# A change to a kernel

A Trainium2 kernel in raw Bass. Each change is traced through the code before it is run; then its result is given, and at the end why.

## The inputs

The reference program's inputs, by name, type and shape:

~~~text
L0_attn_x: float32 [16, 512, 128]
L0_attn_Wq: float32 [16, 64, 128]
L0_attn_bq: float32 [16, 64]
L0_attn_Wk: float32 [16, 64, 128]
L0_attn_bk: float32 [16, 64]
L0_attn_Wv: float32 [16, 64, 128]
L0_attn_bv: float32 [16, 64]
L0_attn_proj: float32 [1024, 128]
L0_ffn_W: float32 [128, 128]
L0_ffn_Wp: float32 [32, 128]
L0_ffn_bp: float32 [32]
L0_ffn_sim: float32 [32, 4]
L0_ffn_temp: float32 [1]
L0_ffn_Wd0: float32 [1, 128]
L0_ffn_Wu0: float32 [128, 1]
L0_ffn_Wd1: float32 [2, 128]
L0_ffn_Wu1: float32 [128, 2]
L0_ffn_Wd2: float32 [4, 128]
L0_ffn_Wu2: float32 [128, 4]
L0_ffn_Wd3: float32 [8, 128]
L0_ffn_Wu3: float32 [128, 8]
~~~

## The kernel

This version passes the check below. Parts that the changes do not touch are left out, as marked.

~~~python
from contextlib import ExitStack
import concourse.bass as bass
from concourse import mybir
F32 = mybir.dt.float32
F32R = mybir.dt.float32r
ALU = mybir.AluOpType
ACT = mybir.ActivationFunctionType
AX_X = mybir.AxisListType.X
P = 128
NBATCH, S, E = 16, 512, 128
H, DH = 16, 64
NPAIR = H // 2
NBLK = S // P
# ... lines 14 to 16 left out
PROJ = 32
PARTS, PART = 3, NEXP * RMAX
GATED = PARTS * PART
NRD = PROJ + PART
# ... lines 21 to 28 left out
OCT = 8
# ... lines 30 to 32 left out
ROWS = S // H
HALF = OCT * ROWS
# ... lines 35 to 38 left out
NROT = 4
# ... lines 40 to 47 left out
V_STEPS = (29, 30, 2, 6, 10, 14, 18, 22)
for _n, _s in enumerate(V_STEPS):
    JOBS[_s] = ("v", _n)
AHEAD = (25, 27, 28, 29, 30, 31)
FIRST_X, FIRST_Q, FIRST_K = 25, 27, 28
# ... lines 53 to 56 left out
HI_KINDS = ("q", "k", "xt")
STEP_ROUTER, STEP_GATED = 1, 17
STEP_EVAC, STEP_BASE, STEP_OUT, STEP_FINAL, STEP_LORA = 20, 24, 21, 21, 24
STEPS_STATS, STEP_AGGR, STEP_VAR = (5, 9), 17, 17
STEP_RSTD, STEP_CENTRE, STEP_SCALE = 18, 19, 21
# ... lines 62 to 67 stand in the diff
def evacuated(s):
    if s % NBLK == 1:
        return [s - 1, s]
    return [] if (s - 1) % NBLK == 1 else [s - 1]
def count_jobs(s, kinds=None):
    jobs = [j for j in JOBS if bank_of(j) == bank_of(s) and (kinds is None or JOBS[j][0] in kinds)]
    return len([j for j in jobs if j in AHEAD]) + len([j for j in jobs if j <= s]), len(jobs)
class Counts:
    def __init__(self, eng, b):
        self.eng, self.b, self.base = eng, b, {}
    def at(self, per_batch, k):
        if isinstance(self.b, int):
            return self.b * per_batch + k
        if per_batch not in self.base:
            self.base[per_batch] = self.eng.snap(self.b * per_batch)
        return self.base[per_batch] + k if k else self.base[per_batch]
    def fixed(self, value):
        if not isinstance(value, int):
            self.eng.compute_val(value)
        return value
# ... lines 88 to 93 left out
    def pair(self, p):
        return self.at(NPAIR, p + 1)
# ... lines 96 to 101 left out
    def job(self, s, back=0):
        n, per_batch = count_jobs(s)
        return self.at(per_batch, n - back * per_batch)
    def hi(self, s, back=0):
        n, per_batch = count_jobs(s, HI_KINDS)
        return self.at(per_batch, n - back * per_batch)
# ... lines 108 to 121 left out
def build(nc, x, Wq, bq, Wk, bk, Wv, bv, proj, W, Wp, bp, sim, temp, Wd, Wu, out):
    with ExitStack() as ctx:
# ... lines 124 to 127 left out
        def sem(name):
            return ctx.enter_context(nc.semaphore(name))
# ... lines 130 to 132 left out
        outp = psum("outp")
# ... lines 134 to 137 left out
        proj_hi = sb("proj_hi", [P, NPAIR, E], F32R)
        proj_lo = sb("proj_lo", [P, NPAIR, E], F32R)
# ... lines 140 to 145 left out
        wut = sb("wut", [P, E], F32R)
        bvt = sb("bvt", [P, P])
# ... lines 148 to 169 left out
        xt = sb("xt", [P, S])
        xt_hi = sb("xt_hi", [P, S], F32R)
        xt_lo = sb("xt_lo", [P, S], F32R)
# ... lines 173 to 175 left out
        osb = sb("osb", [P, NBLK, E])
# ... lines 177 to 185 left out
        den = sb("den", [P, NROT, 2])
        rden = sb("rden", [P, NROT, 2])
# ... lines 188 to 199 stand in the diff
        unorm = sb("unorm", [P, 3, NBLK])
        uprod = sb("uprod", [P, NBLK, NEXP, PROJ])
        lg = sb("lg", [P, 9, NBLK, NEXP])
        row = sb("row", [P, 5, NBLK])
# ... lines 204 to 206 left out
        gated_t = sb("gated_t", [P, S], F32R)
        w_loaded = [sem(f"w_loaded{n}") for n in range(3)]
# ... lines 209 to 214 stand in the diff
        sim_loaded = sem("sim_loaded")
        small_loaded = sem("small_loaded")
# ... lines 217 to 230 left out
        small_ready = sem("small_ready")
# ... lines 232 to 240 left out
        xn_ready = sem("xn_ready")
# ... lines 242 to 249 left out
        z_hi_ready = sem("z_hi_ready")
        z_ready = sem("z_ready")
        o_ready = sem("o_ready")
        y_copied = sem("y_copied")
# ... lines 254 to 261 left out
        job_hi = [sem(f"job_hi{n}") for n in range(2)]
        job_done = [sem(f"job_done{n}") for n in range(2)]
# ... lines 264 to 271 left out
        r_chain = sem("r_chain")
# ... lines 273 to 284 left out
        def _(sp):
# ... lines 286 to 326 left out
            def batch(b):
                c = Counts(sp, b)
                first, last = b == 0 if isinstance(b, int) else False, b is last_batch
                if not last:
                    sp.wait_ge(xn_ready, c.at(1, 1))
                    sp.dma_start(xin[:], rows(x, b + 1)).then_inc(xin_loaded, 16)
# ... lines 333 to 335 left out
                if not first:
                    sp.wait_ge(final_ready, c.at(1, 0))
                    sp.dma_start(rows(out, b - 1), osb[:]).then_inc(out_stored, 16)
                for s in MOVED_STEPS:
                    if s >= STEP_FINAL and not (last and s in AHEAD):
                        move(c, s)
                    if s == STEP_XRES:
                        if not first:
                            sp.wait_ge(out_stored, c.at(16, 0))
                        sp.dma_start(xres[:], rows(x, b)).then_inc(xres_loaded, 16)
            last_batch = NBATCH - 1
            setup = Counts(sp, -1)
            sp.wait_ge(job_done[bank_of(FIRST_Q)], setup.job(FIRST_Q))
            for h in range(2):
# ... lines 350 to 356 stand in the diff
            batch(0)
            for b in range(1, last_batch):
                batch(b)
            batch(last_batch)
            for o in range(NOCT):
                blocks = slice(NBLK // NOCT * o, NBLK // NOCT * (o + 1))
                sp.wait_ge(final_ready, NBATCH + o)
                sp.dma_start(tok(out[last_batch])[:, blocks, :], osb[:, blocks, :]).then_inc(out_stored, 16)
            sp.wait_ge(out_stored, 16 * (NBATCH + 1))
        @block.gpsimd
        def _(pool):
# ... lines 368 to 414 left out
            def pad_low_keys(c, s, setup=False):
                n = JOBS[s][1]
                made = c.fixed(c.job(s))
# ... lines 418 to 420 left out
                pool.wait_ge(job_done[bank_of(s)], made)
# ... lines 422 to 424 left out
                pool.wait_ge(low_padded, c.values(n + (NPAIR if s in AHEAD else 0), 1))
            setup = Counts(pool, -1)
            pool.wait_ge(job_hi[bank_of(FIRST_Q)], setup.hi(FIRST_Q))
# ... lines 428 to 430 left out
            pool.wait_ge(job_hi[bank_of(FIRST_K)], setup.hi(FIRST_K))
# ... lines 432 to 434 left out
            pad_low_keys(setup, KEY_AHEAD, setup=True)
# ... lines 436 to 439 left out
                pool.wait_ge(simnorm_ready, 1)
            sim_root()
# ... lines 442 to 453 stand in the diff
                    part = prob[:, s % NROT, h, 0:width(s)]
                    scale = rden[:, s % NROT, h:h + 1].to_broadcast([P, width(s)])
                    nc.gpsimd.tensor_tensor(part, part, scale, ALU.mult).then_inc(pn_ready, 1)
            def batch(b, last):
                c = Counts(pool, b)
                for s in range(UNITS):
                    if s == STEP_UNORM:
                        squared = c.fixed(c.at(1, 1))
# ... lines 462 to 468 left out
                    if s == STEP_PRODUCTS:
                        pool.wait_ge(simn_ready, 1)
                        pool.wait_ge(job_done[bank_of(STEP_ROUTER)], c.job(STEP_ROUTER))
                        nc.gpsimd.tensor_tensor(usq[:], u[:], u[:], ALU.mult)
# ... lines 473 to 483 stand in the diff
                        centre(c)
                    if s == STEP_SCALE and not last:
# ... lines 486 to 491 left out
        def _(act):
            def weights(k):
                n, half, bank = parts[k]
                act.wait_ge(wbank_ready, k + 1)
                nc.scalar.activation(w_hi[n][:, S * half:S * half + S], bank[:], ACT.Copy).then_inc(w_hi_ready, 1)
            def job(c, s, back=0):
                kind, n = JOBS[s]
                bank = bank_of(s)
                if kind not in HI_KINDS and kind != "v":
                    return
                act.wait_ge(job_ready[bank], c.job(s, back))
                if kind == "v":
                    nc.scalar.activation(v_sb[:, n % NBLK, S * (n // NBLK):S * (n // NBLK) + S], jobp[bank][:], ACT.Copy,
                                         scale=INV_SCALE).then_inc(job_done[bank], 1)
                    return
                if kind == "xt":
                    nc.scalar.activation(xt[:], jobp[bank][:], ACT.Copy).then_inc(xt_ready, 1)
                    nc.scalar.activation(by_parity(xq_hi[:]), evens_first(jobp[bank][:]), ACT.Copy).then_inc(xq_hi_ready, 1)
                    nc.scalar.activation(xt_hi[:], jobp[bank][:], ACT.Copy).then_inc(job_hi[bank], 1)
                elif kind == "k":
                    nc.scalar.activation(k_hi[:], jobp[bank][:], ACT.Identity,
                                         bias=bqk[:, NPAIR + n:NPAIR + n + 1]).then_inc(job_hi[bank], 1)
                else:
                    nc.scalar.activation(q_hi[:, n % 2, :], jobp[bank][:], ACT.Identity,
                                         bias=bqk[:, n:n + 1]).then_inc(job_hi[bank], 1)
            def evacuate_z(c, p):
                act.wait_ge(pv_ready, c.values(p, 1))
                if p % OCT_PAIRS == 0:
                    wait(act, o_ready, c.oct(p // OCT_PAIRS - 2))
                nc.scalar.activation(*z_views(p)[0:2], ACT.Copy).then_inc(z_hi_ready, 1)
# ... lines 522 to 524 left out
            def exponentials(c, s):
                for h in range(2):
                    act.wait_ge(sm_ready, c.head(s, h))
                    part = prob[:, s % NROT, h, 0:width(s)]
# ... lines 529 to 531 left out
            def evacuate_pt(c, s):
                act.wait_ge(t_ready, c.head(s, 0))
                i, p = s % NBLK, s // NBLK
                if i == 0:
                    wait(act, pv_ready, c.values(p - 2, 0))
                src = ptp[0][:, 0:width(s)].rearrange("p (j q) -> p j q", q=P)
                nc.scalar.activation(pt[:, p % 2, 0, 0:i + 1, P * i:P * i + P], src, ACT.Copy)\
                    .then_inc(pt_ready[0], 1)
# ... lines 540 to 603 left out
            def evacuate_half(o):
                act.wait_ge(o_ready, c.oct(o - NOCT))
                cols = slice(HALF * o, HALF * (o + 1))
                nc.scalar.activation(y_t[:, cols], outp[:, cols], ACT.Copy).then_inc(y_copied, 1)
            evacuate_pt(c, -3)
# ... lines 609 to 616 stand in the diff
            def statistics(c, half):
                dve.wait_ge(xin_loaded, c.at(16, 32))
                for n in range(2 * half, 2 * half + 2):
                    last = nc.vector.bn_stats(stats[:, n, :], xin[:, n, :])
                if half == 1:
                    last.then_inc(ln_chain, 1)
            def aggregates(c):
                dve.wait_ge(ln_chain, c.at(2, 3))
                nc.vector.memset(eps[:], LN_EPS)
                for n in range(NBLK):
                    last = nc.vector.bn_aggr(meanvar[:, n, :], stats[:, n, :])
                last.then_inc(ln_chain, 1)
# ... lines 629 to 635 stand in the diff
                if kind == "v":
                    return
                if kind == "xt":
                    dve.wait_ge(xt_ready, c.at(1, 2))
# ... lines 640 to 645 stand in the diff
                    dve.wait_ge(job_ready[bank], c.job(s, back))
                if kind == "k":
                    done = nc.vector.scalar_tensor_tensor(
                        out=k_lo[:], in0=src[:], scalar=bqk[:, NPAIR + n:NPAIR + n + 1],
                        in1=k_hi[:].bitcast(F32), op0=ALU.add, op1=ALU.subtract)
                elif kind == "q":
                    done = nc.vector.scalar_tensor_tensor(
                        out=q_lo[:, n % 2, :], in0=src[:], scalar=bqk[:, n:n + 1],
                        in1=q_hi[:, n % 2, :].bitcast(F32), op0=ALU.add, op1=ALU.subtract)
                elif kind == "xt":
                    done = nc.vector.tensor_tensor(xt_lo[:], xt[:], xt_hi[:].bitcast(F32), ALU.subtract)
                elif kind == "router":
                    rd = src[:, 0:NBLK * NRD].rearrange("p (n r) -> p n r", r=NRD)
                    nc.vector.tensor_tensor(u[:], rd[:, :, 0:PROJ],
                                            bp_b[:].unsqueeze(1).to_broadcast([P, NBLK, PROJ]), ALU.add)
                    done = nc.vector.tensor_copy(dn[:], rd[:, :, PROJ:NRD])
                else:
                    done = nc.vector.tensor_copy(gated_t[0:GATED, :], src[0:GATED, :])
                done.then_inc(job_done[bank], 1)
            nc.vector.memset(k_low[:].bitcast(F32), 0.0).then_inc(tiles_set, 1)
            nc.vector.memset(token_heads, 1.0).then_inc(tiles_set, 1)
            before = Counts(dve, -1)
            for half in range(2):
                statistics(before, half)
            aggregates(before)
            variances(before)
            dve.wait_ge(rstd_ready, 1)
# ... lines 673 to 679 stand in the diff
                ins.then_inc(setup_chain, 1)
                dve.wait_ge(setup_chain, links[0])
            def weights(k):
                n, half, bank = parts[k]
                dve.wait_ge(w_hi_ready, k + 1)
                cols = slice(S * half, S * half + S)
                nc.vector.tensor_tensor(w_lo[n][:, cols], bank[:], w_hi[n][:, cols].bitcast(F32),
                                        ALU.subtract).then_inc(w_lo_ready, 1)
# ... lines 688 to 694 stand in the diff
            dve.wait_ge(small_bank_ready, 1)
            nc.vector.tensor_copy(wrd[:], scores[1][:, P:P + NRD]).then_inc(small_ready, 1)
            link(nc.vector.tensor_copy(wt_hi[:], scores[1][:, 0:P]))
            nc.vector.tensor_tensor(wt_lo[:], scores[1][:, 0:P], wt_hi[:].bitcast(F32), ALU.subtract)\
                .then_inc(small_ready, 1)
            nc.vector.tensor_scalar(bvt[:], scores[1][:, 3 * P:4 * P], INV_SCALE, None, ALU.mult).then_inc(small_ready, 1)
# ... lines 701 to 703 left out
            link(nc.vector.tensor_tensor(sim_sq[:], sim_b[:], sim_b[:], ALU.mult))
            nc.vector.tensor_reduce(sim_norm[:, 0, :], sim_sq[:].rearrange("p a b -> p b a"), AX_X, ALU.add)\
                .then_inc(simsq_ready, 1)
            def experts_up():
                dve.wait_ge(small_loaded, 16 * n_small)
                dve.wait_ge(zeroed, 9 + NEXP)
                up = small_in[:, 2, 0:PART]
                nc.vector.tensor_copy(up_parts[:, 0, :], up)
                link(nc.vector.tensor_copy(up_parts[:, 1, :], up))
                nc.vector.tensor_tensor(up_parts[:, 2, :], up, up_parts[:, 0, :].bitcast(F32), ALU.subtract)\
                    .then_inc(up_ready, 1)
            def similar_units():
                dve.wait_ge(simnorm_ready, 1)
                link(nc.vector.tensor_scalar(sim_norm[:, 2, :], sim_norm[:, 1, :], L2_EPS, None, ALU.max))
                link(nc.vector.reciprocal(sim_norm[:, 3, :], sim_norm[:, 2, :]))
                link(nc.vector.tensor_tensor(sim_unit[:], sim_b[:].rearrange("p a b -> p b a"),
                                             sim_norm[:, 3, :].unsqueeze(2).to_broadcast([P, NEXP, PROJ]), ALU.mult))
# ... lines 721 to 734 stand in the diff
            def maximum(c, s, h):
                cols = width(s)
                bank, first_col = place(s, h)
                scored, turned = c.fixed(c.head(s, 1 if s % NBLK == 0 else h)), c.fixed(c.head(s - NROT, h))
# ... lines 739 to 741 left out
                nc.vector.tensor_tensor_reduce(
                    out=prob[:, s % NROT, h, 0:cols], in0=scores[bank][:, first_col:first_col + cols],
                    in1=mask[:, S - cols:S], scale=-INV_SCALE, scalar=HUGE, op0=ALU.add, op1=ALU.min,
                    accum_out=nmax[:, s % NROT, h:h + 1]).then_inc(sm_ready, 1)
            def evacuate_pt(c, s):
                dve.wait_ge(t_ready, c.head(s, 1))
                i, p = s % NBLK, s // NBLK
                if i == 0:
                    wait(dve, pv_ready, c.values(p - 2, 1))
                src = ptp[1][:, 0:width(s)].rearrange("p (j q) -> p j q", q=P)
                nc.vector.tensor_copy(pt[:, p % 2, 1, 0:i + 1, P * i:P * i + P], src).then_inc(pt_ready[1], 1)
            def low_z(c, p):
                dve.wait_ge(z_hi_ready, c.pair(p))
                high, both, low = z_views(p)
                nc.vector.tensor_tensor(low, both, high.bitcast(F32), ALU.subtract).then_inc(z_ready, 1)
            def final(c):
                dve.wait_ge(y_ready, c.at(1, 0))
                dve.wait_ge(xres_loaded, c.at(16, 0))
                nc.vector.tensor_tensor(osb[:].rearrange("p n e -> p (n e)"), jobp[bank_of(STEP_OUT)][:],
                                        xres[:].rearrange("p n e -> p (n e)"), ALU.add).then_inc(final_ready, 1)
            def over_experts(m):
                return m.unsqueeze(2).to_broadcast([P, NBLK, NEXP])
            logits, shifted, exps, shares, chosen, ranked, top, routed = (lg[:, n, :, :] for n in range(1, 9))
            def router_early(c, s):
                if s == STEP_SUMS:
# ... lines 767 to 772 stand in the diff
                    nc.vector.tensor_tensor(logits, lg[:, 0, :, :], over_experts(unorm[:, 2, :]), ALU.mult)\
                        .then_inc(r_chain, 1)
                    dve.wait_ge(r_chain, c.at(R_CHAIN, 2))
                    nc.vector.tensor_reduce(row[:, 0, :], logits, AX_X, ALU.max).then_inc(r_chain, 1)
# ... lines 777 to 788 stand in the diff
                    dve.wait_ge(r_chain, c.at(R_CHAIN, 4))
                    nc.vector.reciprocal(row[:, 2, :], row[:, 1, :]).then_inc(r_chain, 1)
                    dve.wait_ge(r_chain, c.at(R_CHAIN, 5))
                    nc.vector.tensor_tensor(shares, exps, over_experts(row[:, 2, :]), ALU.mult).then_inc(r_chain, 1)
                    dve.wait_ge(r_chain, c.at(R_CHAIN, 6))
                    nc.vector.tensor_reduce(row[:, 3, :], shares, AX_X, ALU.max).then_inc(r_chain, 1)
                    dve.wait_ge(r_chain, c.at(R_CHAIN, 7))
                    nc.vector.tensor_tensor(chosen, shares, over_experts(row[:, 3, :]), ALU.is_ge)\
                        .then_inc(r_chain, 1)
                    dve.wait_ge(r_chain, c.at(R_CHAIN, 8))
                    nc.vector.tensor_tensor(ranked, chosen, ramp[:], ALU.mult).then_inc(r_chain, 1)
                if s == STEP_PARTS:
                    dve.wait_ge(r_chain, c.at(R_CHAIN, 11))
                    nc.vector.tensor_tensor(routed, shares, top, ALU.mult).then_inc(r_chain, 1)
                    dve.wait_ge(r_chain, c.at(R_CHAIN, 12))
                    nc.vector.tensor_tensor(gated[:].rearrange("p n (e r) -> p n e r", r=RMAX),
                                            dn[:].rearrange("p n (e r) -> p n e r", r=RMAX),
                                            routed.unsqueeze(3).to_broadcast([P, NBLK, NEXP, RMAX]), ALU.mult)\
                        .then_inc(r_chain, 1)
                    dve.wait_ge(r_chain, c.at(R_CHAIN, 13))
                    nc.vector.tensor_copy(gated_parts[:, :, 0:PARTS:2, :],
                                          gated[:].unsqueeze(2).to_broadcast([P, NBLK, 2, PART])).then_inc(r_chain, 1)
                    dve.wait_ge(r_chain, c.at(R_CHAIN, 14))
                    nc.vector.tensor_tensor(gated_parts[:, :, 1, :], gated[:],
                                            gated_parts[:, :, 0, :].bitcast(F32), ALU.subtract)\
                        .then_inc(gated_ready, 1)
            def step(c, s, first=False, last=False, tail=False):
# ... lines 816 to 845 left out
                if s == STEP_VAR and not last:
                    variances(c)
            def batch(b, first, last):
                c = Counts(dve, b)
                for s in range(UNITS):
                    step(c, s, first, last)
                    if first and s == 0:
                        weights(3)
# ... lines 854 to 864 stand in the diff
                batch(b, False, False)
            batch(NBATCH - 1, False, True)
            c = Counts(dve, NBATCH)
            def final_half(o):
                dve.wait_ge(y_ready, NBATCH + o)
                dve.wait_ge(xres_loaded, c.at(16, 0))
                cols = slice(HALF * o, HALF * (o + 1))
                nc.vector.tensor_tensor(osb[:].rearrange("p n e -> p (n e)")[:, cols], jobp[o][:, cols],
# ... lines 873 to 883 stand in the diff
            def job(c, s):
                kind, n = JOBS[s]
                bank = bank_of(s)
                dst = jobp[bank]
                if s == STEP_OUT + 2:
                    wait(pe, final_ready, c.at(1, 0))
                wait(pe, job_done[bank], c.job(s) - 1)
                if kind in ("q", "k"):
                    w = 0 if kind == "q" else 1
                    cols = slice(P * n, P * n + P)
                    high, low = (xq_hi, xq_lo) if kind == "q" else (xt_hi, xt_lo)
                    for a, m in ((w_hi, high), (w_hi, low), (w_lo, high)):
                        done = nc.tensor.matmul(dst[:], a[w][:, cols], m[:], start=a is w_hi and m is high,
                                                stop=a is w_lo)
                elif kind == "v":
                    cols, keys = slice(S * (n // NBLK), S * (n // NBLK) + S), slice(P * (n % NBLK), P * (n % NBLK) + P)
                    for a, m in ((xt_hi, w_hi), (xt_hi, w_lo), (xt_lo, w_hi)):
                        done = nc.tensor.matmul(dst[:], a[:, keys], m[2][:, cols], start=a is xt_hi and m is w_hi,
                                                stop=a is xt_lo)
                elif kind == "xt":
                    pe.wait_ge(xn_ready, c.at(1, 2))
                    for i in range(NBLK):
                        done = nc.tensor.transpose(dst[:, P * i:P * i + P], xn[:, i, :], ident[:])
                elif kind == "router":
                    pe.wait_ge(small_ready, 1)
                    for i in range(NBLK):
                        done = nc.tensor.matmul(dst[:, NRD * i:NRD * i + NRD], xt[:, P * i:P * i + P], wrd[:],
                                                start=True, stop=True)
                else:
                    pe.wait_ge(gated_ready, c.at(1, 1))
                    for i in range(NBLK):
                        done = nc.tensor.transpose(dst[0:PARTS * PART, P * i:P * i + P],
                                                   gated_parts[:, i, :, :].rearrange("p a b -> p (a b)").bitcast(F32),
                                                   ident[:])
                done.then_inc(job_ready[bank], 1)
            def weights(k):
                n, half, bank = parts[k]
# ... lines 921 to 923 left out
                for j in range(4):
                    done = nc.tensor.transpose(bank[:, P * j:P * j + P], w_in[n][:, 4 * half + j, :], ident[:])
                done.then_inc(wbank_ready, 1)
# ... lines 927 to 934 stand in the diff
            nc.tensor.transpose(jobp[0][:, 0:2 * NPAIR], bqk_in[:], ident[0:2 * NPAIR, 0:2 * NPAIR])\
                .then_inc(bqk_bank_ready, 1)
# ... lines 937 to 939 left out
            nc.tensor.matmul(jobp[bank_of(FIRST_Q)][:], w_hi[0][:, 0:P], xq_hi[:], start=True, stop=False)
            pe.wait_ge(w_lo_ready, 1)
            nc.tensor.matmul(jobp[bank_of(FIRST_Q)][:], w_lo[0][:, 0:P], xq_hi[:], start=False, stop=False)
            pe.wait_ge(xq_lo_ready, 1)
            nc.tensor.matmul(jobp[bank_of(FIRST_Q)][:], w_hi[0][:, 0:P], xq_lo[:], start=False, stop=True)\
                .then_inc(job_ready[bank_of(FIRST_Q)], 1)
            pe.wait_ge(bqk_ready, 1)
            pe.wait_ge(w_hi_ready, 2)
            pe.wait_ge(job_hi[bank_of(FIRST_X)], setup.hi(FIRST_X))
            nc.tensor.matmul(jobp[bank_of(FIRST_K)][:], w_hi[1][:, 0:P], xt_hi[:], start=True, stop=False)
            pe.wait_ge(job_done[bank_of(FIRST_X)], setup.job(FIRST_X))
            nc.tensor.matmul(jobp[bank_of(FIRST_K)][:], w_hi[1][:, 0:P], xt_lo[:], start=False, stop=False)
            pe.wait_ge(w_lo_ready, 2)
            nc.tensor.matmul(jobp[bank_of(FIRST_K)][:], w_lo[1][:, 0:P], xt_hi[:], start=False, stop=True)\
                .then_inc(job_ready[bank_of(FIRST_K)], 1)
# ... lines 955 to 963 left out
            for s in LATER[:2]:
                job(setup, s)
            pe.wait_ge(small_ready, 3)
            def value_bias():
# ... lines 968 to 977 stand in the diff
                nc.tensor.matmul(scores[0][:, 0:2 * P].rearrange("p (h k) -> p h k", k=P), q_hi[:, p % 2, 0:P],
                                 k_low[:, :, p % 2, 0:P], start=True, stop=False, skip_group_check=True)
# ... lines 980 to 983 left out
            def score(c, s, first):
# ... lines 985 to 999 left out
            def transpose(c, s):
                for h in range(2):
                    pe.wait_ge(pn_ready, c.head(s, h))
                    wait(pe, pt_ready[h], c.unit(s - 1))
                    for j in range(s % NBLK + 1):
                        done = nc.tensor.transpose(ptp[h][:, P * j:P * j + P], prob[:, s % NROT, h, P * j:P * j + P],
                                                   ident[:])
                    done.then_inc(t_ready, 1)
            def values(c, p, h):
                pe.wait_ge(pt_ready[h], c.unit(NBLK * p + NBLK - 1))
                if h == 0:
                    wait(pe, z_ready, c.pair(p - 1))
                if h == 0 and p in (0, NPAIR // 2):
                    for bank in range(2):
                        made = [js for js in V_STEPS[:4] if js not in AHEAD] if p == 0 else V_STEPS[4:]
                        made = [js for js in made if bank_of(js) == bank]
                        if made:
                            pe.wait_ge(job_done[bank], c.job(max(made)))
                col = DH * (2 * (p % NPAIR) + h)
                z0 = S // 2 * h
                for j in reversed(range(NBLK)):
                    for odd in range(2):
                        seen = pt[:, p % 2, h, j, :].rearrange("p (i t q) -> p i t q", t=2, q=P // 2)[:, j:, odd, :]
                        done = nc.tensor.matmul(zp[DH * odd:DH * odd + DH, z0 + P // 2 * j:z0 + S // 2],
                                                v_sb[:, j, col:col + DH], seen, start=j == NBLK - 1, stop=j == 0,
                                                skip_group_check=True)
# ... lines 1026 to 1032 stand in the diff
                        done = nc.tensor.matmul(outp[:, cols:cols + OCT * ROWS], a[:, n, :], m[:, o % 2, n, :, :],
                                                start=False, stop=False, skip_group_check=True)
                if quarter == 3:
                    done.then_inc(o_ready, 1)
            def base(c):
                wait(pe, y_copied, c.at(1, 0))
                for a, m in ((wt_hi, xt_hi), (wt_hi, xt_lo), (wt_lo, xt_hi)):
                    nc.tensor.matmul(outp[:], a[:], m[:], start=a is wt_hi and m is xt_hi, stop=False,
                                     skip_group_check=True)
            def lora(c):
                pe.wait_ge(job_done[bank_of(STEP_GATED)], c.job(STEP_GATED))
                nc.tensor.matmul(outp[:], wut[:], gated_t[:], start=False, stop=False, skip_group_check=True)
            def transpose_sum(c, tail):
                bank = bank_of(STEP_OUT)
                if not tail:
                    pe.wait_ge(job_done[bank], c.job(STEP_OUT))
                pe.wait_ge(y_copied, c.at(1, 0))
                for i in range(NBLK):
                    cols = slice(P * i, P * i + P)
                    done = nc.tensor.transpose(jobp[bank][:, cols], y_t[:, cols], ident[:])
                done.then_inc(y_ready, 1)
            def step(c, s, first=False, last=False, tail=False):
# ... lines 1055 to 1067 left out
                for h in range(2):
                    p = due(s, LAG_PV[h], NBLK, first, tail)
                    if p is not None:
                        values(c, p, h)
                for o in range(NOCT):
                    for quarter in range(4):
                        n = due(s, OCT_STEPS * o + LAG_OUT[o][quarter], UNITS, first, tail)
                        if n is not None:
# ... lines 1076 to 1081 stand in the diff
                    lora(c)
            def batch(b, first, last):
                c = Counts(pe, b)
                for s in range(UNITS):
# ... lines 1086 to 1092 stand in the diff
                batch(b, False, False)
            batch(NBATCH - 1, False, True)
            c = Counts(pe, NBATCH)
            def transpose_half(o):
                pe.wait_ge(y_copied, NBATCH + o)
                for i in range(NBLK // NOCT * o, NBLK // NOCT * (o + 1)):
# ... lines 1099 to 1125 stand in the diff
_NAMES = ([f"L0_attn_{n}" for n in _INS] + [f"L0_ffn_{n}" for n in _FFN]
          + [f"L0_ffn_Wd{n}" for n in range(NEXP)] + [f"L0_ffn_Wu{n}" for n in range(NEXP)])
# ... lines 1128 to 1142 left out
~~~

## The check

Each version is built for the chip and then run in the instruction-level simulator with its race detector on. The run must end, and the outputs must be finite and agree with the reference within bounds. A version can fail by a data race, a semaphore race, a deadlock, NaN or inf, wrong values, a read of memory that it has not written, or a refusal by the build. The simulator fills memory that was never written with NaN and refuses most reads of bytes that still belong to an earlier tile. The race detector takes semaphore waits and drains, with what follows from them, as order. Queue order serves between TensorE's matmuls and transposes, except in the row-tile case below; on another engine it does not order a compute instruction's write after an earlier compute instruction's read, whatever the distance. It also counts as data races, when nothing orders them, two engines on one PSUM bank and 32-partition quadrant, reads included; two matmuls from different row tiles of one tiling mode into one bank and quadrant; and two Pool instructions in which different Q7 cores both read or both write the same 16 partitions, the cores being counted from each operand's start partition. A wait on an engine's compute instruction covers its earlier compute instructions. Most reads of SBUF or PSUM bytes last written under another tensor's name are refused, padding included.

## Change 1, to the kernel above

~~~diff
--- before.py
+++ after.py
@@ -62,6 +62,7 @@
 STEP_XRES = 28
 STEP_PRODUCTS, STEP_UNORM, STEP_EXPERTS = 3, 4, 7
 R_CHAIN = 14
+STEP_SPLIT, STEP_SUMMED, STEP_UP, STEP_BIAS_BANK, STEP_BIAS = (6, 10), 14, 13, 18, 21
 STEP_SUMS, STEP_LOGITS, STEP_WEIGHTS, STEP_FIRST, STEP_PARTS = 5, 6, 9, 10, 13
 def bank_of(s):
     return s % 2
@@ -188,12 +189,12 @@
         prob = sb("prob", [P, NROT, 2, S])
         pt = sb("pt", [P, 2, 2, NBLK, S])
         w_in = [pt[:, n // 2, n % 2, 0:2, :].rearrange("p a (c e) -> p (a c) e", e=E) for n in range(3)]
-        projs = pt[:, 1, 1, 0:2, :].rearrange("p a (c e) -> p (a c) e", e=E)
         bv_rows = pt[:, 1, 1, 2, 0:P]
         token_heads = pt[:, 1, 0, 2:4, :].rearrange("p a b -> p (a b)")
         z_hi = sb("z_hi", [P, 2, NPAIR, OCT, ROWS], F32R)
         z_lo = sb("z_lo", [P, 2, NPAIR, OCT, ROWS], F32R)
         y_t = sb("y_t", [P, S])
+        proj_in = (y_t[:].rearrange("p (c e) -> p c e", e=E), osb[:])
         u = sb("u", [P, NBLK, PROJ])
         dn = sb("dn", [P, NBLK, PART])
         usq = sb("usq", [P, NBLK, PROJ])
@@ -209,6 +210,9 @@
         bqk_loaded = sem("bqk_loaded")
         proj_loaded = sem("proj_loaded")
         proj_split = sem("proj_split")
+        proj_summed = sem("proj_summed")
+        wut_ready = sem("wut_ready")
+        xn_block = sem("xn_block")
         bv_loaded = sem("bv_loaded")
         heads_marked = sem("heads_marked")
         bias_bank_ready = sem("bias_bank_ready")
@@ -350,7 +354,9 @@
                 sp.dma_start(q_parts[other(h), h, 0, :].bitcast(F32),
                              q_lo[own(h), 0, :].bitcast(F32)).then_inc(qk_moved[0], 16)
             sp.wait_ge(qk_moved[0], setup.moved(NPAIR))
-            sp.dma_start(projs, proj.rearrange("(c p) e -> p c e", p=P)).then_inc(proj_loaded, 16)
+            for half in range(2):
+                sp.dma_start(proj_in[half], proj.rearrange("(c p) e -> p c e", p=P)[:, NBLK * half:NBLK * half + NBLK, :])\
+                    .then_inc(proj_loaded, 16)
             for s in MOVED_STEPS:
                 if s in LATER:
                     move(setup, s)
@@ -442,12 +448,25 @@
             nc.gpsimd.tensor_tensor(gated_t[:], token_heads[:, 0:S], token_heads[:, S:2 * S], ALU.add)\
                 .then_inc(heads_marked, 1)
             pool.wait_ge(heads_marked, 4)
-            def projection_parts():
-                pool.wait_ge(proj_loaded, 16)
-                nc.gpsimd.tensor_copy(proj_hi[:], projs).then_inc(proj_split, 1)
-                pool.wait_ge(proj_split, 1)
-                nc.gpsimd.tensor_tensor(proj_lo[:], projs, proj_hi[:].bitcast(F32), ALU.subtract)\
-                    .then_inc(proj_split, 1)
+            def projection_parts(half):
+                chunks = slice(NBLK * half, NBLK * half + NBLK)
+                pool.wait_ge(proj_loaded, 32)
+                nc.gpsimd.tensor_copy(proj_hi[:, chunks, :], proj_in[half]).then_inc(proj_split, 1)
+                pool.wait_ge(proj_split, 2 * half + 1)
+                nc.gpsimd.tensor_tensor(proj_lo[:, chunks, :], proj_in[half], proj_hi[:, chunks, :].bitcast(F32),
+                                        ALU.subtract).then_inc(proj_split, 1)
+            def projection_sum():
+                pool.wait_ge(proj_split, 4)
+                nc.gpsimd.tensor_tensor(proj_in[0], proj_in[0], proj_in[1], ALU.add).then_inc(proj_summed, 1)
+                for n, cols in enumerate((2 * E, E)):
+                    pool.wait_ge(proj_summed, n + 1)
+                    nc.gpsimd.tensor_tensor(y_t[:, 0:cols], y_t[:, 0:cols], y_t[:, cols:2 * cols], ALU.add)\
+                        .then_inc(proj_summed, 1)
+            def low_inputs(c):
+                made = c.fixed(c.hi(FIRST_X))
+                pool.wait_ge(job_hi[bank_of(FIRST_X)], made)
+                nc.gpsimd.tensor_tensor(xt_lo[:], xt[:], xt_hi[:].bitcast(F32), ALU.subtract)\
+                    .then_inc(job_done[bank_of(FIRST_X)], 1)
             def normalise(c, s):
                 pool.wait_ge(r_ready, c.unit(s))
                 for h in range(2):
@@ -473,11 +492,15 @@
                         nc.gpsimd.tensor_tensor(uprod[:], u[:].unsqueeze(2).to_broadcast([P, NBLK, NEXP, PROJ]),
                                                 simn[:].unsqueeze(1).to_broadcast([P, NBLK, NEXP, PROJ]), ALU.mult)\
                             .then_inc(products_ready, 1)
+                    if s == FIRST_X and not last:
+                        low_inputs(c)
                     normalise(c, s)
                     if s in JOBS and JOBS[s][0] == "k" and not (last and s in AHEAD):
                         pad_low_keys(c, s)
-                    if b == 0 and s == 1:
-                        projection_parts()
+                    if b == 0 and s in STEP_SPLIT:
+                        projection_parts(STEP_SPLIT.index(s))
+                    if b == 0 and s == STEP_SUMMED:
+                        projection_sum()
                     if s == STEP_RSTD and not last:
                         root(c)
                     if s == STEP_CENTRE and not last:
@@ -609,8 +632,8 @@
             evacuate_z(c, -2)
             evacuate_pt(c, -2)
             evacuate_pt(c, -1)
+            evacuate_z(c, -1)
             evacuate_half(0)
-            evacuate_z(c, -1)
             evacuate_half(1)
         @block.vector
         def _(dve):
@@ -629,7 +652,7 @@
             def variances(c):
                 dve.wait_ge(ln_chain, c.at(2, 4))
                 nc.vector.tensor_tensor(var_eps[:], meanvar[:, :, 1], eps[:], ALU.add).then_inc(var_ready, 1)
-            def job(c, s, back=0):
+            def job(c, s, back=0, setup=False):
                 kind, n = JOBS[s]
                 bank = bank_of(s)
                 src = jobp[bank]
@@ -640,6 +663,8 @@
                     dve.wait_ge(xq_hi_ready, c.at(1, 2))
                     nc.vector.tensor_tensor(by_parity(xq_lo[:]), evens_first(xt[:]),
                                             by_parity(xq_hi[:].bitcast(F32)), ALU.subtract).then_inc(xq_lo_ready, 1)
+                    if not setup:
+                        return
                 if kind in HI_KINDS:
                     dve.wait_ge(job_hi[bank], c.hi(s, back))
                 else:
@@ -673,7 +698,7 @@
             for n in range(NBLK):
                 done = nc.vector.tensor_scalar(xn[:, n, :], xin[:, n, :], meanvar[:, n, 0:1], rstd[:, n:n + 1],
                                                ALU.subtract, ALU.mult)
-            done.then_inc(xn_ready, 1)
+                done.then_inc(xn_block if n < NBLK - 1 else xn_ready, 1)
             links = [0]
             def link(ins):
                 links[0] += 1
@@ -688,7 +713,7 @@
             weights(0)
             dve.wait_ge(bqk_bank_ready, 1)
             nc.vector.tensor_copy(bqk[:], jobp[0][:, 0:2 * NPAIR]).then_inc(bqk_ready, 1)
-            job(before, FIRST_X)
+            job(before, FIRST_X, setup=True)
             weights(1)
             job(before, FIRST_Q)
             job(before, FIRST_K)
@@ -721,14 +746,13 @@
                 dve.wait_ge(gate_scale_ready, 1)
                 nc.vector.tensor_scalar(simn[:], sim_unit[:], gate_scale[:, 0:1], None, ALU.mult).then_inc(simn_ready, 1)
             def value_bias():
-                dve.wait_ge(proj_split, 2)
                 dve.wait_ge(bias_bank_ready, 1)
-                nc.vector.tensor_copy(wut[0:GATED, :], outp[0:GATED, 2 * P:3 * P]).then_inc(small_ready, 1)
+                nc.vector.tensor_copy(wut[0:GATED, :], outp[0:GATED, 2 * P:3 * P]).then_inc(wut_ready, 1)
                 dve.wait_ge(heads_marked, 4)
                 link(nc.vector.tensor_copy(bias_hi[GATED:P, :], outp[GATED:P, 0:E]))
-                link(nc.vector.scalar_tensor_tensor(
+                nc.vector.scalar_tensor_tensor(
                     out=wut[GATED:P, :], in0=bias_hi[GATED:P, :].bitcast(F32), scalar=late_rows[GATED:P, 0:1],
-                    in1=outp[GATED:P, 0:E], op0=ALU.mult, op1=ALU.add))
+                    in1=outp[GATED:P, 0:E], op0=ALU.mult, op1=ALU.add).then_inc(wut_ready, 1)
             def reciprocals(c, s):
                 dve.wait_ge(p_ready, c.head(s, 1))
                 nc.vector.reciprocal(rden[:, s % NROT, :], den[:, s % NROT, :]).then_inc(r_ready, 1)
@@ -767,6 +791,12 @@
                     dve.wait_ge(products_ready, c.at(1, 1))
                     nc.vector.tensor_reduce(unorm[:, 0, :], usq[:], AX_X, ALU.add).then_inc(unorm_ready, 1)
                     nc.vector.tensor_reduce(lg[:, 0, :, :], uprod[:], AX_X, ALU.add).then_inc(r_chain, 1)
+                if s == STEP_FIRST:
+                    dve.wait_ge(r_chain, c.at(R_CHAIN, 9))
+                    nc.vector.tensor_reduce(row[:, 4, :], ranked, AX_X, ALU.max).then_inc(r_chain, 1)
+                    dve.wait_ge(r_chain, c.at(R_CHAIN, 10))
+                    nc.vector.tensor_tensor(top, ranked, over_experts(row[:, 4, :]), ALU.is_ge).then_inc(r_chain, 1)
+            def router_late(c, s):
                 if s == STEP_LOGITS:
                     dve.wait_ge(unorm_root, c.at(1, 1))
                     dve.wait_ge(r_chain, c.at(R_CHAIN, 1))
@@ -777,12 +807,6 @@
                     dve.wait_ge(r_chain, c.at(R_CHAIN, 3))
                     nc.vector.tensor_tensor(shifted, logits, over_experts(row[:, 0, :]), ALU.subtract)\
                         .then_inc(lg_ready, 1)
-                if s == STEP_FIRST:
-                    dve.wait_ge(r_chain, c.at(R_CHAIN, 9))
-                    nc.vector.tensor_reduce(row[:, 4, :], ranked, AX_X, ALU.max).then_inc(r_chain, 1)
-                    dve.wait_ge(r_chain, c.at(R_CHAIN, 10))
-                    nc.vector.tensor_tensor(top, ranked, over_experts(row[:, 4, :]), ALU.is_ge).then_inc(r_chain, 1)
-            def router_late(c, s):
                 if s == STEP_WEIGHTS:
                     dve.wait_ge(lg_exp, c.at(1, 1))
                     nc.vector.tensor_reduce(row[:, 1, :], exps, AX_X, ALU.add).then_inc(r_chain, 1)
@@ -854,11 +878,12 @@
                         job(before, LATER[2])
                     if first and s == 1:
                         weights(4)
-                        experts_up()
                         weights(5)
                     if first and s == 2:
                         similar_units()
-                    if first and s == 3:
+                    if first and s == STEP_UP:
+                        experts_up()
+                    if first and s == STEP_BIAS:
                         value_bias()
             batch(0, True, False)
             for b in range(1, NBATCH - 1):
@@ -873,11 +898,11 @@
                                         xres[:].rearrange("p n e -> p (n e)")[:, cols], ALU.add).then_inc(final_ready, 1)
             reciprocals(c, -1)
             evacuate_pt(c, -3)
+            evacuate_pt(c, -2)
             low_z(c, -2)
-            evacuate_pt(c, -2)
             evacuate_pt(c, -1)
+            low_z(c, -1)
             final_half(0)
-            low_z(c, -1)
             final_half(1)
         @block.tensor
         def _(pe):
@@ -927,8 +952,10 @@
             setup = Counts(pe, -1)
             pe.wait_ge(consts_ready, 1)
             weights(0)
-            pe.wait_ge(xn_ready, 1)
             for i in range(NBLK):
+                pe.wait_ge(xn_block, min(i + 1, NBLK - 1))
+                if i == NBLK - 1:
+                    pe.wait_ge(xn_ready, 1)
                 done = nc.tensor.transpose(scores[0][:, P * i:P * i + P], xn[:, i, :], ident[:])
             done.then_inc(job_ready[bank_of(FIRST_X)], 1)
             pe.wait_ge(bqk_loaded, 32)
@@ -968,10 +995,8 @@
                 pe.wait_ge(up_ready, 1)
                 nc.tensor.transpose(outp[0:PARTS * PART, 2 * P:3 * P],
                                     up_parts[:].rearrange("p a b -> p (a b)").bitcast(F32), ident[:])
-                pe.wait_ge(proj_loaded, 16)
-                for n in range(NPAIR):
-                    done = nc.tensor.matmul(outp[:, 0:E], bvt[:], projs[:, n, :], start=n == 0, stop=n == NPAIR - 1)
-                done.then_inc(bias_bank_ready, 1)
+                pe.wait_ge(proj_summed, 3)
+                nc.tensor.matmul(outp[:, 0:E], bvt[:], y_t[:, 0:E], start=True, stop=True).then_inc(bias_bank_ready, 1)
             def first_scores(c, s):
                 p = s // NBLK
                 wait(pe, sm_ready, c.head(s - 1, 0))
@@ -1026,7 +1051,7 @@
                 done.then_inc(pv_ready, 1)
             def project(c, o, quarter):
                 pe.wait_ge(z_ready, c.pair(OCT_PAIRS * (o + 1) - 1))
-                pe.wait_ge(proj_split, 2)
+                pe.wait_ge(proj_split, 4)
                 cols = OCT * ROWS * (o % NOCT)
                 for n in range(NPAIR // 4 * quarter, NPAIR // 4 * (quarter + 1)):
                     for a, m in ((proj_hi, z_hi), (proj_hi, z_lo), (proj_lo, z_hi)):
@@ -1076,6 +1101,8 @@
                             project(c, NOCT * n + o, quarter)
                 if tail:
                     return
+                if first and s == STEP_BASE:
+                    pe.wait_ge(wut_ready, 2)
                 if s == STEP_BASE:
                     base(c)
                 if s == STEP_LORA:
@@ -1086,7 +1113,7 @@
                     step(c, s, first, last)
                     if first and s == 1:
                         weights(5)
-                    if first and s == 2:
+                    if first and s == STEP_BIAS_BANK:
                         value_bias()
             batch(0, True, False)
             for b in range(1, NBATCH - 1):
@@ -1099,27 +1126,30 @@
                     cols = slice(P * i, P * i + P)
                     done = nc.tensor.transpose(jobp[o][:, cols], y_t[:, cols], ident[:])
                 done.then_inc(y_ready, 1)
-            def project_last():
+            def project_last(part):
                 terms = [(proj_hi, z_hi, n) for n in range(NPAIR)] + [(proj_lo, z_hi, n) for n in range(NPAIR)]
                 terms += [(proj_hi, z_lo, n) for n in range(NPAIR)]
-                pe.wait_ge(z_hi_ready, c.pair(-1))
-                for k, (a, m, n) in enumerate(terms):
-                    if k == 2 * NPAIR:
-                        pe.wait_ge(z_ready, c.pair(-1))
+                if part == 0:
+                    pe.wait_ge(z_hi_ready, c.pair(-1))
+                else:
+                    pe.wait_ge(z_ready, c.pair(-1))
+                for a, m, n in terms[:2 * NPAIR] if part == 0 else terms[2 * NPAIR:]:
                     done = nc.tensor.matmul(outp[:, HALF:2 * HALF], a[:, n, :], m[:, 1, n, :, :],
                                             start=False, stop=False, skip_group_check=True)
-                done.then_inc(o_ready, 1)
+                if part == 1:
+                    done.then_inc(o_ready, 1)
             transpose(c, -3)
             for h in range(2):
                 values(c, -2, h)
             transpose(c, -2)
+            transpose(c, -1)
             project(c, -2, 2)
-            project(c, -2, 3)
-            transpose(c, -1)
             for h in range(2):
                 values(c, -1, h)
+            project(c, -2, 3)
+            project_last(0)
             transpose_half(0)
-            project_last()
+            project_last(1)
             transpose_half(1)
 _INS = ["x", "Wq", "bq", "Wk", "bk", "Wv", "bv", "proj"]
 _FFN = ["W", "Wp", "bp", "sim", "temp"]
~~~

### Trace

1. Hunks in order.
- Constants add STEP_SPLIT, STEP_SUMMED, STEP_UP, STEP_BIAS_BANK and STEP_BIAS.
- `projs` leaves `pt`; `proj_in` is now `y_t` and `osb`.
- New semaphores are `proj_summed`, `wut_ready` and `xn_block`.
- SP loads proj with two DMAs on `proj_loaded`.
- Pool gains split halves, `projection_sum` and `low_inputs`, with calls at steps 25, 6, 10 and 14.
- The ACT tail puts `evacuate_z(-1)` before `evacuate_half(0)`.
- DVE `job` gains `setup` and returns early for xt. Setup xn is signalled per block. `value_bias` uses `wut_ready` and drops a `proj_split` wait.
- Router stage LOGITS moves from the early to the late function. `experts_up` moves to step 13 and `value_bias` to step 21.
- The DVE tail is reordered.
- PE: the per-block xn wait, one bias matmul on `y_t`, `proj_split` 4, a `wut_ready` wait before base, `value_bias` at step 18, `project_last` in two parts, and a reordered tail.

2. Projection load and split. Two DMAs of 16 meet `wait_ge(proj_loaded, 32)`, so only the full total passes. Half 0: the copy gives `proj_split` 1, wait 1, the subtract gives 2. Half 1: the copy gives 3, wait 2*1+1 = 3, the subtract gives 4. PE waits for 4. Shapes are [128,4,128] on both sides. The counts agree.

3. Projection sum. It waits for `proj_split` 4, so both halves have been read before `y_t` is overwritten. The first add gives `proj_summed` 1. For n=0, wait 1, columns 0:256 += 256:512, giving 2. For n=1, wait 2, 0:128 += 128:256, giving 3. PE waits for 3 and multiplies `bvt` by `y_t[:, 0:E]`. The old loop used the same `bvt` for all eight chunks, so the sum is equal by linearity. All operands are SBUF and start at partition 0. Later writers of `osb` (DVE final, batch 1) follow `bias_bank_ready`, which follows `proj_summed` 3. The ACT write of `y_t` in batch 1 follows PE work issued after the bias matmul, through `o_ready`.

4. Does `value_bias` in batch 0 collide with other uses of `outp`? PE writes it after step 18 and DVE reads it at step 21 behind `bias_bank_ready`. PE then executes `pe.wait_ge(wut_ready, 2)` at step 24, before `base`. The second increment is on the last DVE instruction, so it also covers the earlier copies. `lora` follows `base` on PE. PE step 18 needs DVE step 13 (`up_ready`) and Pool step 14, both behind it, so no cycle is visible. Whether an omitted line still waits for `small_ready` 4, or whether `small_in` or `up_parts` shares storage, is not printed.

5. `pt` after the dropped `proj_split` wait: the third region no longer holds proj. `token_heads` sits in `pt[:, 1, 0, 2:4]`. Pool itself waits for `heads_marked` 4 before any normalise, and ACT's write there waits through `t_ready` and `pn_ready`. That ordering survives.

6. `xt_lo` on Pool. `low_inputs` waits for `job_hi[1]` at `c.hi(25)`, the value DVE used with back=0. ACT's `xt` and `xt_hi` writes come before that increment. `job_done[1]` now gets its increment for 25 from Pool. Job 27 waits for `c.job(27) - 1`, which is that increment, so increments stay serialised. Job 28 uses bank 0 but follows job 27 on PE, so `xt_lo` is covered. The last batch skips it by `not last`.

7. Is `xq_lo` still ordered before job 27? Formerly DVE's `job_done` increment came after `xq_lo`; now Pool's increment says nothing of it. The printed q branch has no `xq_lo_ready` wait. Score waits on `sm_ready` (`head(s - 1, 0)` for first scores) may supply the order if they precede job 27, but the body of `score` and the PE step order are left out. This stays a possible second fault.

8. Router: chain values remain SUMS 1, LOGITS 2 and 3, WEIGHTS 4 to 9, FIRST 10 and 11, PARTS 12 to 14. Steps 5, 6, 9, 10 and 13 keep that order. For xn, blocks wait 1, 2, 3, then 3 plus `xn_ready` 1; DVE makes three block increments and one `xn_ready`. Both agree.

9. Tail, for deadlock. PE `transpose(-1)` waits for `pt_ready` of unit -2, which ACT and DVE supply after `transpose(-2)`. DVE `low_z(-2)` needs ACT `evacuate_z(-2)`, which needs `values(-2)`, already issued. `values(-1, 0)` needs `z_ready` pair -2. ACT `evacuate_z(-1)` needs `values(-1)`. `evacuate_half(0)` needs `o_ready` of oct -2 from `project(c, -2, 3)`. All resolve.

10. Tail, for the `outp` bank. `base` issues a 512-column fp32 matmul into `outp[:]`, so `outp` is one 2 KiB bank. HALF is 8*32 = 256. ACT `evacuate_half(0)` does `act.wait_ge(o_ready, c.oct(o - NOCT))` and reads `outp[:, 0:256]`. PE after `project(c, -2, 3)` goes directly to `project_last(0)`, whose only wait is `pe.wait_ge(z_hi_ready, c.pair(-1))`, and writes `outp[:, 256:512]` with 16 matmuls. Which engine is held back?

11. `z_hi_ready` pair -1 comes from ACT `evacuate_z(-1)`, now placed before `evacuate_half(0)`, so it does not cover that read. `y_copied` is what signals the read: batches 1 to 15 give 15, `evacuate_half(0)` gives 16, and `transpose_half(0)` waits for NBATCH+0 = 16. Before the change `transpose_half(0)` stood ahead of `project_last()`, so that wait protected the matmuls. Now it stands after part 0. In the other direction, `o_ready` for oct -2 is incremented before part 0, and part 0 increments nothing. So neither order exists, while both touch all four quadrants of one bank. The Trainium skill's PSUM page says a TensorE write and a ScalarE read in one bank and quadrant collide even at disjoint columns.

12. `project_last(1)` follows the `y_copied` 16 wait and is safe against half 0. ACT half 1 waits for the last `o_ready`. Only part 0 is exposed.

13. Weighing: the unordered pair in step 11 follows from printed lines on every schedule; the `xq_lo` doubt in step 7 would also be a data race, earlier in time, but rests on unseen lines. No deadlock or value fault was found. The forecast is a data race, a PSUM bank conflict on `outp` between `project_last(0)` and `evacuate_half(0)`.

Verdict before the run: it fails with a data race (chance of passing: 4 in 100).

### Result

The version failed with a data race.

~~~text
PsumBankConflict: PSUM bank conflict (core 0): Activation READ(outp) and the earlier PE WRITE(outp) both use PSUM bank 5, partitions 0-31, and nothing orders them: the earlier instruction is PE instruction #8786 and engine Activation is only synchronized with PE instructions through #8770.
Prior Instruction I-29765 :  PE Matmult out=[dt.float32@outp_set+256:[[512, 128], [1, 256]]] in=[dt.float32r@z_hi_set+3840:[[4096, 128], [1, 256]], dt.float32r@proj_lo_set+896:[[1024, 128], [1, 128]]] start_tensor_calc=False stop_tensor_calc=False tile_size=(128, 128) tile_position=(0, 0) 
Current Instruction I-8495 : ACT Activation wait:S[o_ready]>=31 out=[dt.float32@y_t_set:[[512, 128], [1, 256]]] in=[dt.float32@outp_set:[[512, 128], [1, 256]], 0, 1, 0] func=ActivationFunctionType.Copy  update:S[y_copied]++1
~~~

## Trying a fix

Step 11 found it: `o_ready` >= 31 reaches PE #8770, the last matmul of `project(c, -2, 3)`; #8786 is the sixteenth of `project_last(0)`. Issuing part 0 before `project(c, -2, 3)` puts it under that increment and keeps it ahead of the `y_copied` wait.

~~~diff
--- before.py
+++ after.py
@@ -1147,6 +1147,6 @@
             for h in range(2):
                 values(c, -1, h)
+            project_last(0)
             project(c, -2, 3)
-            project_last(0)
             transpose_half(0)
             project_last(1)
~~~

ACT's read for half 0 then follows all part 0 matmuls, and PE issues no `outp` write until `y_copied` reaches 16. ACT runs `evacuate_z(c, -1)` before its `o_ready` wait, so no cycle forms; counts stay equal, and the two calls accumulate into disjoint columns. The `xq_lo` doubt of step 7 rests on unseen lines, but the run reached the tail without reporting it, so it weighs little. Chance of passing: 89 in 100.

The patched version passed the check.

The pass confirms that ordering part 0 ahead of the `o_ready` increment cures the fault; the patched version was not run on a chip. The split and the reordered ACT and DVE tails stay. Given up is the overlap: `evacuate_half(0)` now waits for part 0, and `project(c, -2, 3)` comes behind the `z_hi_ready` wait. Placing `transpose_half(0)` ahead of `project_last(0)` would be another place to mend.

## Why change 1 failed

The deciding rule is in the check and the Trainium skill's PSUM page: two engines on one bank and quadrant collide even at disjoint columns. Before the change two orders protected the read: the `y_copied` wait in `transpose_half(0)` preceded every second-half matmul of `project_last()`, and ACT ran `evacuate_half(0)` before `evacuate_z(c, -1)`, so `z_hi_ready` covered it. On a chip an overlap gives status 1004 and mostly wrong data for the reader, so harm is possible there; not run.

The trace in hindsight. The forecast was right, and by the real cause. Steps 10 and 11 decided it, and both hold.

Step 7 (`xq_lo` against job 27) rested on the omitted body of `score` and the omitted PE step order; the patched version keeps those lines and passed, so the detector finds that pair ordered. Step 4's doubt about omitted `small_ready` waits and shared storage is settled for the check in the same way. Step 9 found no deadlock in the failing order; the patched order, which differs in one swap on PE, ran to the end. Step 5 miscounts the region: `projs` was `pt[:, 1, 1, 0:2]`, in the fourth region of `pt`, while the third, `pt[:, 1, 0]`, holds `w_in[2]` and `token_heads`. Nothing in the verdict rests on it.

To carry over. When a reordering lets TensorE write some columns of a PSUM bank while another engine evacuates other columns in the same quadrant, look for an order between that evacuation and the new matmuls, one way or the other; disjoint columns do not help, and a signal the reader sends before its read does not cover it.
